# A change to a kernel

A Trainium2 kernel in raw Bass. Each change is traced through the code before it is run; then its result is given, and at the end why.

## The inputs

From the reference program:

~~~python
kernel_name = 'mk_adaln_d2_jaxref_r8_193ed4'
~~~

The reference program's inputs, by name, type and shape:

~~~text
L0_attn_x: float32 [4, 1024, 128]
L0_attn_Wk: float32 [128, 128]
L0_attn_bk: float32 [128]
L0_attn_Wv: float32 [128, 512]
L0_attn_bv: float32 [512]
L0_attn_Wf: float32 [512, 128]
L0_attn_bf: float32 [128]
L0_ffn_router_w: float32 [8, 128]
L0_ffn_router_bias: float32 [8]
L0_ffn_sw1: float32 [128, 256]
L0_ffn_sw3: float32 [128, 256]
L0_ffn_sw2: float32 [256, 128]
L0_ffn_ew1: float32 [8, 128, 128]
L0_ffn_ew2: float32 [8, 128, 128]
L0_c: float32 [4, 128]
L0_wmod: float32 [128, 768]
L1_attn_qkv_w: float32 [384, 128]
L1_attn_proj_w: float32 [128, 128]
L1_attn_proj_b: float32 [128]
L1_attn_curvature: float32 [1, 4, 1, 1]
L1_ffn_router_w: float32 [16, 128]
L1_ffn_bias: float32 [16]
L1_ffn_gate_w: float32 [16, 128, 128]
L1_ffn_up_w: float32 [16, 128, 128]
L1_ffn_down_w: float32 [16, 128, 128]
L1_ffn_sh_gate_w: float32 [128, 256]
L1_ffn_sh_up_w: float32 [128, 256]
L1_ffn_sh_down_w: float32 [256, 128]
L1_c: float32 [4, 128]
L1_wmod: float32 [128, 768]
~~~

## The kernel

This version passes the check below. Parts that the changes do not touch are left out, as marked.

~~~python
from contextlib import ExitStack
import numpy as np
import concourse.bass as bass
from concourse import mybir
P = 128
B, N, D = 4, 1024, 128
NT = N // P
CH = 512
NC = N // CH
HEADS, HD = 16, 8
UNITS = HEADS // 4
SLOTS = 3
# ... lines 13 to 32 left out
NS = len(STEPS)
PIECES = []
for _qb in range(NT):
# ... lines 36 to 64 left out
NOBODY = -1
# ... lines 66 to 74 left out
def score_jobs(l):
    steps = STD_UNITS[l] * NS
    jobs = [(False, 0, 0), (False, 0, 1)]
    for p in range(POSITIONS[l]):
        if p + 1 < steps:
            jobs += [(False, p + 1, 0), (False, p + 1, 1)]
        if l and hyp_at(p) != NOBODY:
            jobs.append((True, hyp_at(p), hyp_at(p) % 2))
    return jobs
JOBS = [score_jobs(l) for l in range(2)]
def output_order(l):
    outs = [(NS * u + 4 + 8 * c, u, c) for u in range(STD_UNITS[l]) for c in range(NC)]
    if l:
        outs += [(HYP_POS[2 * (4 + 8 * c) - 1] + 5, HYP_UNIT, c) for c in range(NC)]
    return sorted(outs)
OUTS = [output_order(l) for l in range(2)]
def side_plan(l, more):
    plan = {p: [] for p in range(-1, POSITIONS[l] + 1)}
    def pieces(u, first, last, chunks=BOTH):
        every = [("piece", what) for what in piece_groups(l, u, chunks)]
        cost = [64 + what[2] * PIECES[what[3]][2] for _, what in every]
        widths = [1 if l else STEPS[p % NS][3] for p in range(first, last + 1)]
        n, spent = 0, 0
        for i, p in enumerate(range(first, last + 1)):
            share = sum(cost) * sum(widths[:i + 1]) / sum(widths)
            while n < len(every) and (spent < share - 1e-6 or p == last):
                plan[p].append(every[n])
                spent += cost[n]
                n += 1
        plan[last].append(("maxima", (u, chunks)))
    if l == 0:
        pieces(0, -1, -1)
        plan[-1].append(("max", (0, BOTH)))
        if more:
            plan[0].append(("out", (0,)))
            plan[1].append(("out", (1,)))
        for u in range(1, UNITS):
            first = NS * (u - 1)
            pieces(u, first, first + NS - 4)
            plan[first + NS - 3].append(("max", (u, BOTH)))
    else:
        pieces(HYP_UNIT, -1, -1, (0,))
        plan[0].append(("max", (HYP_UNIT, (0,))))
        pieces(HYP_UNIT, 0, 6, (1,))
        pieces(1, 6, 9)
        plan[7].append(("maxima1", (HYP_UNIT, (1,))))
        plan[8].append(("maxima2", (HYP_UNIT, (1,))))
        plan[9].append(("max", (HYP_UNIT, (1,))))
        plan[10].append(("max", (1, BOTH)))
        pieces(2, 13, 21)
        plan[22].append(("max", (2, BOTH)))
        if more:
            for c in range(NC):
                plan[23].append(("xT", (c,)))
                plan[24 + c].append(("stats0", (c,)))
                plan[26 + c].append(("norm0", (c,)))
                plan[28 + c].append(("hT", (c,)))
                plan[30 + c].append(("kp", (c,)))
        for i, (p, u, c) in enumerate(OUTS[l]):
            plan[min(p + 2, POSITIONS[l])].append(("turn", (i, u, c)))
    n = 0
    for p in sorted(plan):
        items = []
        for kind, what in plan[p]:
            on_pe = kind not in ("maxima", "maxima1", "maxima2", "stats0", "norm0")
            items.append((kind, n if on_pe else None, what))
            n += on_pe
        plan[p] = items
    return plan
SIDE = {(l, more): side_plan(l, more) for l in range(2) for more in (False, True)}
def side_bank(g):
    return (6, 7)[g % 2]
def side_count(l, more, kind, what):
    side = SIDE[l, more]
    return [g for p in side for k, g, w_ in side[p] if (k, w_) == (kind, what)][0] + 1
class Guest:
    def __init__(self, parts):
        self.parts = parts
        self.place = next(parts, None)
# ... lines 154 to 164 stand in the diff
class Ffn:
    def __init__(self, name, experts, gated):
        self.name, self.experts, self.gated = name, experts, gated
        self.work = [("shared", f, c) for f in range(2) for c in range(NC)]
# ... lines 169 to 175 stand in the diff
def adaln_kernel(nc, ins, out):
    with ExitStack() as ctx:
        def sb(name, shape, dt=F32):
            return ctx.enter_context(nc.sbuf_tensor(name, shape, dt))
        def sem(name):
            s = ctx.enter_context(nc.semaphore(name))
            loop_sems.append(s)
            return s
        loop_sems = []
        ps = ctx.enter_context(nc.psum_tensor("ps", [P, 8, CH], F32))
        w = {}
        first_loads, late_loads = [], []
        def weight(name, shape, src, dt=F32):
            w[name] = sb("w_" + name, shape, dt)
            (first_loads if name in FIRST_WEIGHTS else late_loads).append((w[name][:], src))
        def blocks(a):
            return a.rearrange("(k p) m -> p k m", p=P)
        def experts(a):
            return a.rearrange("e p m -> p e m")
        weight("wk", [P, D], ins["Wk"])
        weight("wv", [P, 512], ins["Wv"])
        weight("wf", [P, 4, D], blocks(ins["Wf"]))
        weight("q", [P, D], ins["wq"])
        weight("qs", [P, D], ins["wqs"])
        weight("k", [P, D], ins["wk1"])
        weight("ks", [P, D], ins["wks"])
        weight("v", [P, D], ins["wv1"])
        weight("proj", [P, D], ins["proj"])
        for l, p in ((0, "L0"), (1, "L1")):
            e = FFN[l].experts
            weight(f"router{l}", [P, e], ins[p + "_router"])
            weight(f"rbias{l}", [P, e], ins[p + "_rbias"].rearrange("(a e) -> a e", a=1).broadcast_to([P, e]))
            weight(f"shg{l}", [P, 256], ins[p + "_shg"])
            weight(f"shu{l}", [P, 256], ins[p + "_shu"])
            weight(f"shd{l}", [P, 2, D], blocks(ins[p + "_shd"]))
            weight(f"gate{l}", [P, e, P], experts(ins[p + "_gate"]))
            if l:
                weight("up1", [P, e, P], experts(ins["L1_up"]))
            weight(f"down{l}", [P, e, D], experts(ins[p + "_down"]))
        weight("cols", [P, 16], ins["cols"])
        weight("tri", [P, 16, 16], ins["tri"].rearrange("(a e) f -> a e f", a=1).broadcast_to([P, 16, 16]))
        weight("after", [P, 16], ins["after"].rearrange("(a e) -> a e", a=1).broadcast_to([P, 16]))
        weight("ident", [P, P], ins["ident"])
        weight("heads8", [P, P], ins["heads8"])
        weight("hsel", [P, 4], ins["hsel"])
        weight("maskt", [P, P], ins["maskt"])
        weight("c", [P, 2 * B], ins["c"])
        cols = w["cols"]
        zeros = w["maskt"][:].bitcast(BF16)[:, 0:P]
        C_BK, C_BF, C_PB, C_QS, C_COS, C_BV = 0, 1, 2, 4, 5, 8
        identb = sb("identb", [P, P], BF16)
        maskqk = sb("maskqk", [P, P], BF16)
        ones32 = sb("ones32", [P, 32])
        consts = sb("consts", [P, 8])
        mod = sb("mod", [P, 2, 6, B])
        hyp = sb("hyp", [P, 8])
        curvb = sb("curvb", [P, 4])
        xTs = sb("xT", [P, 2, N])
        hTs = sb("hT", [P, 2, N])
        xin = sb("xin", [P, NT, D])
        xn = sb("xn", [P, NT, D])
        kT = sb("kT", [P, N])
        st = sb("st", [P, NT, 6])
        mv = sb("mv", [P, NT, 2])
        sd = sb("sd", [P, 2, NT])
        qop = sb("qop", [P, SLOTS, 4, N], BF16)
        kop = sb("kop", [P, SLOTS, 4, N], BF16)
        vt = sb("vt", [P, NT, HEADS * 32])
        pr = sb("pr", [P, 3, 4, CH])
        wb = sb("wb", [P, 2, 4, CH])
        osb = sb("osb", [P, 2, CH])
        rsb = sb("rsb", [P, 2, CH])
        on = sb("on", [P, UNITS, N])
        mx = sb("mx", [P, 2, 4, NT, 2])
        nm = sb("nm", [P, 2, 32])
        nr = sb("nr", [P, 3, 32])
        nmp = sb("nmp", [P, 96], BF16)
        mrow = sb("mrow", [96, P], BF16)
# ... lines 254 to 257 left out
        lg = osb[:].rearrange("p a b -> p (a b)").rearrange("p (i t e) -> p i t e", i=8, t=NT)
# ... lines 259 to 283 left out
        tp = on[:, 3, CH + 256:CH + 256 + 96].bitcast(BF16).rearrange("p (t s i h) -> p t s i h", t=NT, s=2, i=3)
        tp9 = on[:, 1, 0:288].bitcast(BF16).rearrange("p (t s r) -> p t s r", t=NT, s=2)
# ... lines 286 to 305 left out
        class Attn:
            def __init__(self, l):
                n = f"a{l}_"
                if l:
                    self.proj, self.proj_used = sem(n + "proj"), sem(n + "proj_used")
                self.parts = sem(n + "parts")
                self.stored = [sem(n + f"stored{i}") for i in range(2)]
                self.v = sem(n + "v")
                self.vps = sem(n + "vps")
                self.ops = [sem(n + f"ops{u}") for u in range(UNITS)]
                self.maxrow = [sem(n + f"maxrow{u}") for u in range(UNITS)]
                self.side = sem(n + "side")
                self.side_out = sem(n + "side_out")
                self.nmp = sem(n + "nmp")
                self.scores = sem(n + "scores")
                self.exps = sem(n + "exps")
                self.cut = sem(n + "cut")
                self.pv = sem(n + "pv")
                self.o_out = sem(n + "o_out")
                if l == 0:
                    self.s_out, self.rs = sem(n + "s_out"), sem(n + "rs")
                    self.on, self.gelu = sem(n + "on"), sem(n + "gelu")
                self.final = sem(n + "final")
                self.x = sem(n + "x")
        at = [Attn(0), Attn(1)]
        v_ones, tables = sem("v_ones"), sem("tables")
        gb_in = [sem(f"gb_in{r}") for r in range(4)]
        sq_ready, ss_ready, ss_cl = sem("sq_ready"), sem("ss_ready"), sem("ss_cl")
        norm_ready, factors, scaled = sem("norm_ready"), sem("factors"), sem("scaled")
        t_norms, t_col, t_sum, t_inv, t_chain, t_parts, t_ps, t_row, t_krow = (sem("t_" + n) for n in (
            "norms", "col", "sum", "inv", "chain", "parts", "ps", "row", "krow"))
        hyp_mx, hyp_s = sem("hyp_mx"), sem("hyp_s")
        hyp_stored = [sem(f"hyp_stored{i}") for i in range(2)]
        hm_stored, hm_in = sem("hm_stored"), [sem(f"hm_in{c}") for c in range(NC)]
        h_prod, h_arg, h_sq, h_root, h_sum, h_log, h_lin, h_score, h_sub, h_exp, h_cut, h_pv = (
            sem("h_" + n) for n in ("prod", "arg", "sq", "root", "sum", "log", "lin", "score", "sub", "exp", "cut",
                                    "pv"))
        y_turn, y_T = sem("y_turn"), sem("y_T")
        class FfnSems:
            def __init__(self, l):
                n = f"f{l}_"
                self.logits, self.score = sem(n + "logits"), sem(n + "score")
                self.parts, self.gps, self.gates = sem(n + "parts"), sem(n + "gps"), sem(n + "gates")
                self.up, self.act, self.hid, self.down = (
                    sem(n + "up"), sem(n + "act"), sem(n + "hid"), sem(n + "down"))
                self.shared, self.ucopy = sem(n + "shared"), sem(n + "ucopy")
                if l:
                    self.prod = sem(n + "prod")
                self.gstored = sem(n + "gstored")
                self.x = sem(n + "x")
        fs = [FfnSems(0), FfnSems(1)]
        x_for = [None, at[0].x, fs[0].x, None]
        def chunk(t, c):
            return t[:, c * CH:(c + 1) * CH]
        def tensor_program(pe, b):
            def turn_tiles(src, bank, done, first=None):
                for t in range(NT):
                    if first:
                        first(t)
                    mm = pe.transpose(ps[:, bank + t // 4, (t % 4) * P:(t % 4 + 1) * P], src(t), w["ident"][:])
                    if t % 4 == 3:
                        mm.then_inc(done, 1)
            def idle(bank, times):
                for _ in range(times):
                    pe.matmul(ps[:, bank, :], zeros, identb[:].unsqueeze(1).broadcast_to([P, 4, P]),
                              start=True, stop=True)
            def layer_norm(n, b):
                idle(4, (None, 3, 0, 14)[n])
                turn_tiles(lambda t: xT(b)[:, t * P:(t + 1) * P], 0, ln_tok[n],
                           (lambda t: pe.wait_ge(x_for[n], t // 4 + 1)) if n < 3 else None)
                idle(4, 9)
                turn_tiles(lambda t: xn[:, t, :], 2, ln_back[n],
                           lambda t: pe.wait_ge(ln_norm[n], t + 1))
            def project(wt, c, bank, done):
                pe.matmul(ps[:, bank, :], wt, chunk(hT(b), c), start=True, stop=True).then_inc(done, 1)
            def attention(l):
                a = at[l]
                more = b > 0 if l == 0 else b + 1 < B
                def count(kind, what):
# ... lines 385 to 393 stand in the diff
                    def rotated(i, c):
                        n0, n1 = (("q", "qs"), ("k", "ks"))[i]
                        if i:
                            pe.wait_ge(a.proj_used, c + 1)
                        else:
                            pe.wait_ge(h_ready[2], c + 1)
                        project(w[n0][:], c, 4 + c, a.proj)
                        project(w[n1][:], c, 6 + c, a.proj)
                    def head_sums(i, c):
                        pe.wait_ge(sq_ready, 2 * i + c + 1)
                        if i:
                            pe.wait_ge(a.proj_used, 3 + c)
                        pe.matmul(ps[:, (6 if i else 0) + c, :], w["heads8"][:], squares[i][:, c, :], start=True,
                                  stop=True).then_inc(ss_ready, 1)
                    def token_sums(i, c):
                        for t in range(4):
                            col = (i * NT + 4 * c + t) * 4
                            mm = pe.matmul(ps[:, 2, col:col + 4], squares[i][:, c, t * P:(t + 1) * P], w["hsel"][:],
                                           start=True, stop=True)
                        mm.then_inc(t_norms, 1)
                    rotated(0, 0)
                    rotated(0, 1)
                    rotated(1, 0)
                    head_sums(0, 0)
                    rotated(1, 1)
                    head_sums(0, 1)
                    token_sums(0, 0)
                    token_sums(0, 1)
                    head_sums(1, 0)
                    head_sums(1, 1)
                    token_sums(1, 0)
                    token_sums(1, 1)
                    for t in range(NT):
                        if t == 0:
                            pe.wait_ge(a.proj_used, 4)
                        mm = pe.matmul(ps[:, 4 + t // 4, (t % 4) * P:(t % 4 + 1) * P], hT(b)[:, t * P:(t + 1) * P],
                                       w["v"][:], start=True, stop=True)
                        if t % 4 == 3:
                            mm.then_inc(a.vps, 1)
                    pe.wait_ge(ss_cl, 2)
                    idle(0, 36)
                    pe.wait_ge(t_parts, 1)
                    for side in range(2):
                        if side:
                            pe.wait_ge(ss_cl, 4)
                        for t in range(NT):
                            mm = pe.matmul(ps[0:36, (6 if side else 2) + t // 4, (t % 4) * P:(t % 4 + 1) * P],
                                           tp9[:, t, side], identb[:], start=True, stop=True)
                        mm.then_inc(t_ps, 1)
                def side_job(kind, g, what):
                    if g == 0:
                        pe.wait_ge(a.v if l == 0 else a.proj_used, NT if l == 0 else 4)
                        if l == 0 and more:
                            pe.wait_ge(fs[1].gates, NC)
                    elif g >= 2:
                        pe.wait_ge(a.side_out, g - 1)
                    bank = side_bank(g)
                    if kind == "piece":
                        u, j0, heads, p = what
                        qb, k0, wd, _ = PIECES[p]
                        if (j0, p) == (0, 0):
                            if is_hyp(l, u):
                                idle(0, 22)
                            pe.wait_ge(a.ops[u], OPS_HYP if is_hyp(l, u) else OPS)
                        k = K_HYP if is_hyp(l, u) else PAIRS
                        diag = k0 + wd == (qb + 1) * P
                        for j in range(j0, j0 + heads):
                            o = ps[:, bank, (j - j0) * wd:(j - j0 + 1) * wd]
                            mm = pe.matmul(o, qop[0:k, slot(l, u), j, qb * P:(qb + 1) * P],
                                           kop[0:k, slot(l, u), j, k0:k0 + wd], start=True, stop=not diag)
                            if diag:
                                mm = pe.matmul(o[:, wd - P:wd], identb[:], maskqk[:], start=False, stop=True)
                    elif kind == "max":
                        pe.wait_ge(a.nmp, MAXES[l].index(what) + 1)
                        if is_hyp(l, what[0]):
                            mm = pe.transpose(ps[0:32, bank, 0:P], nm[:, nth(l, HYP_UNIT) % 2, :], w["ident"][:])
                        else:
                            mm = pe.matmul(ps[0:96, bank, 0:P], nmp[:], identb[:], start=True, stop=True)
                    elif kind == "out":
                        c = what[0]
                        pe.wait_ge(fs[1].x, c + 1)
# ... lines 475 to 499 left out
                def take_banks():
                    n = score_job[0]
                    score_job[0] += 1
                    if n == 0:
# ... lines 504 to 507 left out
                        elif b:
                            pe.wait_ge(fs[1].x, NC)
# ... lines 510 to 553 left out
                def values(g, extra):
# ... lines 555 to 562 left out
                    if kb == 0:
                        if g == 0:
                            pe.wait_ge(a.v, NT if l == 0 else 2)
# ... lines 566 to 574 left out
                        if l and j == 3:
                            mm.then_inc(a.pv, 1)
                    if l == 0:
                        for j in range(4):
                            mm = pe.matmul(ps[32 * j:32 * j + 32, 5, o0:o0 + wd], ones32[:],
                                           pr[:, g % 3, j, o0:o0 + wd], start=kb == 0, stop=last,
                                           tile_position=(0, 32 * j))
                        mm.then_inc(a.pv, 1)
                def hyp_values(k):
                    c, kb, q0, wd, diag = STEPS[k // 2]
                    o0 = q0 - c * CH
                    if diag:
                        pe.wait_ge(h_cut, hyp_diagonals(k + 1))
                    else:
                        pe.wait_ge(h_exp, k + 1)
                    if kb == 0 and c and k % 2 == 0:
                        pe.wait_ge(a.o_out, out_before(HYP_UNIT, c))
                    z = hyp_z(b, k)
                    for i in range(2):
                        j = 2 * (k % 2) + i
                        h = 4 * HYP_UNIT + j
                        mm = pe.matmul(ps[32 * j:32 * j + 32, 5, o0:o0 + wd], vt[:, kb, 32 * h:32 * h + 32],
                                       z[:, i], start=kb == 0, stop=kb == 4 * c + 3, tile_position=(0, 32 * j))
                    mm.then_inc(h_pv, 1)
                def jobs_at(p):
                    return [x for x in SIDE[l, more][p] if x[1] is not None]
                if l == 0:
                    yield from values_projection()
                    for kind, n, what in jobs_at(-1):
                        yield piece_place(n) if kind == "piece" else MAXIMA_AT
                        side_job(kind, n, what)
                    yield LAST + 1
                else:
                    for x in jobs_at(-1):
                        side_job(*x)
                steps = STD_UNITS[l] * NS
                scores(0, [])
                for p in range(POSITIONS[l] + 1):
                    extra = jobs_at(p)
                    if p + 1 < steps:
                        scores(p + 1, extra)
                    if p < steps:
                        values(p, extra)
                    if l and hyp_at(p - 4) != NOBODY:
                        hyp_values(hyp_at(p - 4))
                    for x in extra:
                        side_job(*x)
                    if l and hyp_at(p) != NOBODY:
                        hyp_scores(hyp_at(p))
                if l:
                    turns = [count("turn", (i, u, c)) for i, (_, u, c) in enumerate(OUTS[l])]
                    for t in range(NT):
                        pe.wait_ge(a.side_out, max(n for n, x in zip(turns, OUTS[l]) if x[2] == t // 4))
                        mm = pe.transpose(ps[:, t // 4, (t % 4) * P:(t % 4 + 1) * P], kT[:, t * P:(t + 1) * P],
                                          w["ident"][:])
                        if t % 4 == 3:
                            mm.then_inc(y_turn, 1)
                    for c in range(NC):
                        pe.wait_ge(y_T, c + 1)
                        pe.matmul(ps[:, 2 + c, :], w["proj"][:], chunk(hT(b), c), start=True,
                                  stop=True).then_inc(a.final, 1)
                else:
                    pe.wait_ge(a.exps, 2 * NS * UNITS)
                    idle(2, 13)
                    if b == 0:
                        pe.wait_ge(s_late, late)
                    for c in range(NC):
                        for u in range(UNITS):
                            pe.wait_ge(a.gelu, UNITS * c + u + 1)
                            mm = pe.matmul(ps[:, c, :], w["wf"][:, u, :], on[:, u, c * CH:(c + 1) * CH],
                                           start=u == 0, stop=u == UNITS - 1)
                        mm.then_inc(a.final, 1)
            def ffn(l, b, guest):
                f, g = FFN[l], fs[l]
                E, R = f.experts, len(f.gate_banks)
                for t in range(NT):
                    pe.wait_ge(h_ready[2 * l + 1], t // 4 + 1)
                    mm = pe.matmul(ps[:, 7, t * E:(t + 1) * E], hT(b)[:, t * P:(t + 1) * P], w[f"router{l}"][:],
                                   start=True, stop=True)
# ... lines 654 to 659 stand in the diff
                def up(i):
                    kind, e, c = f.work[i]
                    h = chunk(hT(b), c)
                    if i in f.gates_at:
                        gates(f.gates_at.index(i))
                    if i >= R:
                        pe.wait_ge(g.act, i - R + 1)
                    if 2 <= i < 2 * NC + 2:
                        pe.wait_ge(g.ucopy, i - 1)
                    elif i >= 2 and f.gated:
                        pe.wait_ge(g.prod, i - 1 - 2 * NC)
                    wt = w[f"shg{l}"][:, e * P:(e + 1) * P] if kind == "shared" else w[f"gate{l}"][:, e, :]
                    mm = pe.matmul(ps[:, f.gate_banks[i % R], :], wt, h, start=True, stop=True)
                    if kind == "shared" or f.gated:
                        wt = w[f"shu{l}"][:, e * P:(e + 1) * P] if kind == "shared" else w["up1"][:, e, :]
                        mm = pe.matmul(ps[:, 4 + i % 2, :], wt, h, start=True, stop=True)
                    mm.then_inc(g.up, 1)
                def down(i):
                    kind, e, c = f.work[i]
                    if kind == "shared":
                        pe.wait_ge(g.shared, i + 1)
                    else:
                        pe.wait_ge(g.hid, i + 1 - 2 * NC)
                    wt = w[f"shd{l}"][:, e, :] if kind == "shared" else w[f"down{l}"][:, e, :]
                    pe.matmul(ps[:, c, :], wt, fh[:, i % 3, :], start=i < NC,
                              stop=i == f.last[c]).then_inc(g.down, 1)
                up(0)
                up(1)
                for i in range(len(f.work)):
                    if i + 2 < len(f.work):
                        up(i + 2)
                    guest.until(i)
                    down(i)
            def alone(parts):
                Guest(parts).until(LAST + 1)
            nobody = Guest(iter(()))
            if b == B:
                layer_norm(3, b - 1)
                ffn(1, b - 1, nobody)
                turn_tiles(lambda t: xT(b - 1)[:, t * P:(t + 1) * P], 2, s_out_tok,
                           lambda t: pe.wait_ge(fs[1].x, t // 4 + 1))
                return
            first = Guest(attention(0))
            if b:
                layer_norm(3, b - 1)
                ffn(1, b - 1, first)
            first.until(LAST + 1)
            layer_norm(1, b)
            ffn(0, b, nobody)
            layer_norm(2, b)
            alone(attention(1))
        def scalar_program(act, b):
            chain = [0]
            def exp_tables():
                nc.scalar.preload_act_table_set("natural_log_exp_and_others")
            def link(i):
                chain[0] += 1
                i.then_inc(act_chain, 1)
                act.wait_ge(act_chain, chain[0])
            def layer_norm(n, b):
                l, j = n // 2, 3 * (n % 2)
                exp_tables()
                for c in range(NC):
                    act.wait_ge(ln_back[n], c + 1)
                    nc.scalar.activation(chunk(hT(b), c), ps[:, 2 + c, :], ACT.Identity,
                                         scale=mod[:, l, j + 1, b:b + 1],
                                         bias=mod[:, l, j, b:b + 1]).then_inc(h_ready[n], 1)
# ... lines 727 to 733 stand in the diff
                a = at[1]
                def square(i, c):
                    act.wait_ge(norm_ready, 2 * i + c + 1)
                    nc.scalar.activation(squares[i][:, c, :], chunk((on[:, 0, :], kT[:])[i], c),
                                         ACT.Square).then_inc(sq_ready, 1)
                def factor(i, c):
                    n = 2 * i + c
                    r = chunk(F[i], c)
                    act.wait_ge(ss_ready, n + 1)
                    nc.scalar.activation(r, ps[:, (6 if i else 0) + c, :], ACT.Relu,
                                         bias=consts[:, 5:6]).then_inc(ss_cl, 1)
                    act.wait_ge(ss_cl, n + 1)
                    link(nc.scalar.activation(r, r, ACT.Ln, bias=consts[:, 4:5]))
                    nc.scalar.activation(r, r, ACT.Exp, scale=consts[:, 6:7]).then_inc(factors, 1)
                square(0, 0)
                square(0, 1)
                factor(0, 0)
                square(1, 0)
                factor(0, 1)
                square(1, 1)
                factor(1, 0)
                act.wait_ge(t_norms, 4)
                nc.scalar.copy(tA, ps[:, 2, 0:64]).then_inc(t_col, 1)
                factor(1, 1)
                act.wait_ge(t_sum, 1)
                link(nc.scalar.activation(tR, tA, ACT.Ln))
                nc.scalar.activation(tR, tR, ACT.Exp, scale=-0.5).then_inc(t_inv, 1)
                act.wait_ge(v_ones, 1)
                for c in range(NC):
                    act.wait_ge(a.vps, c + 1)
                    for t in range(4):
                        ins_ = nc.scalar.copy(vt[:, 4 * c + t, :].rearrange("p (h e) -> p h e", e=32)[:, :, 0:HD],
                                              ps[:, 4 + c, t * P:(t + 1) * P].rearrange("p (h e) -> p h e", e=HD))
                    ins_.then_inc(a.v, 1)
                act.wait_ge(t_ps, 1)
                nc.scalar.copy(trow[0].rearrange("p (a b) -> p a b", a=2), ps[0:36, 2:4, :]).then_inc(t_row, 1)
                act.wait_ge(t_ps, 2)
                act.wait_ge(scaled, 2)
                nc.scalar.copy(trow[1].rearrange("p (a b) -> p a b", a=2), ps[0:36, 6:8, :]).then_inc(t_krow, 1)
            def attention(l):
                a = at[l]
                more = l == 1 and b + 1 < B
                if l == 0:
                    exp_tables()
                def std0(c):
                    y = sd[:, 0, 4 * c:4 * c + 4]
                    act.wait_ge(ln_var[0], c + 1)
                    link(nc.scalar.activation(y, mv[:, 4 * c:4 * c + 4, 1], ACT.Ln, bias=consts[:, 0:1]))
                    nc.scalar.activation(y, y, ACT.Exp, scale=-0.5).then_inc(ln_std[0], 1)
                def sums_out(u, c):
                    i = NC * u + c
                    act.wait_ge(a.pv, NS * u + 4 + 8 * c)
                    if i >= 2:
                        act.wait_ge(a.on, i - 1)
                    nc.scalar.activation(rsb[:, i % 2, :], ps[:, 5, :], ACT.Ln).then_inc(a.s_out, 1)
                    act.wait_ge(a.s_out, i + 1)
                    nc.scalar.activation(rsb[:, i % 2, :], rsb[:, i % 2, :], ACT.Exp, scale=-1.0).then_inc(a.rs, 1)
                def hyp_max_root(c):
                    z = nr[:, 0, :].rearrange("p (j q) -> p j q", q=NT)[:, :, 4 * c:4 * c + 4]
                    act.wait_ge(hyp_mx, 2 * c + 1)
                    link(nc.scalar.activation(z, z, ACT.Ln))
                    nc.scalar.activation(z, z, ACT.Exp, scale=0.5).then_inc(hyp_s, 1)
                def hyp_max(c):
                    z = nr[:, 0, :].rearrange("p (j q) -> p j q", q=NT)[:, :, 4 * c:4 * c + 4]
                    act.wait_ge(hyp_mx, 2 * c + 2)
                    link(nc.scalar.activation(z, z, ACT.Ln, bias=consts[:, 1:2]))
                    for j in range(4):
                        ins_ = nc.scalar.activation(z[:, j], z[:, j], ACT.Ln, scale=hyp[:, 4 + j:5 + j],
                                                    bias=consts[:, 2:3])
                    link(ins_)
                    nc.scalar.activation(z, z, ACT.Exp, scale=-1.0).then_inc(hyp_s, 1)
                def hyp_root(k):
                    z = hyp_z(b, k)
                    act.wait_ge(h_sq, k + 1)
                    link(nc.scalar.activation(z, z, ACT.Ln))
                    nc.scalar.activation(z, z, ACT.Exp, scale=0.5).then_inc(h_root, 1)
                def hyp_log(k):
                    z = hyp_z(b, k)
# ... lines 812 to 873 left out
            def ffn(l, guest):
                f, g = FFN[l], fs[l]
                E, R = f.experts, len(f.gate_banks)
                act.wait_ge(g.logits, 1)
                nc.scalar.activation(lg[:, 0, :, 0:E], ps[:, 7, 0:NT * E].rearrange("p (t e) -> p t e", e=E),
                                     ACT.Exp, scale=-1.0).then_inc(g.score, 1)
                for i, (kind, e, c) in enumerate(f.work):
                    if i in f.gates_at:
                        n = f.gates_at.index(i)
                        act.wait_ge(g.gps, n + 1)
                        nc.scalar.copy(gT[0:E, n, :], ps[0:E, 7, :]).then_inc(g.gates, 1)
# ... lines 885 to 895 left out
            first = Guest(values_out()) if b < B else nobody
            if b:
                layer_norm(3, b - 1)
                ffn(1, first)
            first.until(LAST)
            if b == B:
# ... lines 902 to 908 left out
        def vector_program(dve, b):
# ... lines 910 to 943 left out
            def operand_parts(l, first, p, src, r):
                done = at[l].parts
                nc.vector.tensor_copy(p[:, 0, :], src).then_inc(done, 1)
                dve.wait_ge(done, first + 1)
                link(nc.vector.tensor_tensor(r, src, p[:, 0, :], ALU.subtract))
                nc.vector.tensor_copy(p[:, 1, :], r).then_inc(done, 1)
                dve.wait_ge(done, first + 2)
                nc.vector.tensor_tensor(p[:, 2, :], r, p[:, 1, :], ALU.subtract).then_inc(done, 1)
                dve.wait_ge(done, first + 3)
            def prepare():
                a = at[1]
# ... lines 955 to 976 left out
            def attention(l):
                a = at[l]
                more = b > 0 if l == 0 else b + 1 < B
                def count(kind, what):
                    return side_count(l, more, kind, what)
                def maxima(u, chunks):
                    n, k = nth(l, u), len(max_heads(l, u))
                    lo, hi = 4 * chunks[0], 4 * chunks[-1] + 4
                    def of(t):
                        return t.rearrange("p (j q) -> p j q", q=NT)[:, :, lo:hi]
                    m3 = nm[:, n % 2, :].rearrange("p (j q) -> p j q", q=NT)
# ... lines 988 to 994 left out
                    if 1 in chunks:
                        ins_ = nc.vector.tensor_tensor(m3[:, 0:k, 4:NT], x2[:, 0:k, 4:NT, 0], x2[:, 0:k, 4:NT, 1],
# ... lines 997 to 1010 left out
                def of_hyp(t, c):
                    return t.rearrange("p (j q) -> p j q", q=NT)[:, :, 4 * c:4 * c + 4]
# ... lines 1013 to 1022 left out
                def side_job(kind, g, what):
# ... lines 1024 to 1084 left out
                    else:
# ... lines 1086 to 1090 left out
                        y = kT[:].rearrange("p (t u j e) -> p t u j e", t=NT, u=UNITS, j=4)
# ... lines 1092 to 1127 left out
                if l == 0:
                    yield -2
                    operand_parts(0, 0, parts0[:, 1], kin, kT[:])
                    yield -1
                    operand_parts(0, 3, parts0[:, 0], hT(b), kT[:])
                    for kind, n, what in SIDE[l, more][-1]:
                        yield piece_place(n) + 1 if kind == "piece" else MAXIMA_AT + (kind == "max")
                        side_job(kind, n, what)
                    yield LAST + 1
# ... lines 1137 to 1139 left out
                for p in range(POSITIONS[l] + 1):
# ... lines 1141 to 1146 left out
                    first = len(SIDE[l, more][p]) // 2 if shift != NOBODY else 99
                    for x in SIDE[l, more][p][:first]:
# ... lines 1149 to 1151 left out
                    for x in SIDE[l, more][p][first:]:
# ... lines 1153 to 1177 left out
                link(nc.vector.tensor_tensor(dst, dst, w["after"][:, 16 - E:16].unsqueeze(1).broadcast_to([P, T, E]),
                                             ALU.add))
                link(nc.vector.tensor_scalar(dst, dst, k - 0.5, None, ALU.is_lt))
            def route(l, c, stage):
                f, g = FFN[l], fs[l]
# ... lines 1183 to 1243 left out
            def ffn(l, b, guest):
                f, g = FFN[l], fs[l]
# ... lines 1246 to 1252 left out
                for i, (kind, e, c) in enumerate(f.work):
# ... lines 1254 to 1270 left out
                    if i - f.first[0] < 4:
                        route(l, 1, i - f.first[0])
# ... lines 1273 to 1275 left out
                guest.until(LAST)
                update(1)
            nobody = Guest(iter(()))
            first = Guest(attention(0)) if b < B else nobody
            if b:
                layer_norm(3)
                first.until(-2)
                ffn(1, b - 1, first)
            first.until(LAST + 1)
            if b < B:
# ... lines 1286 to 1291 left out
                Guest(attention(1)).until(LAST + 1)
# ... lines 1293 to 1297 left out
        def pool_program(pool, b):
            chain = [0]
            def products(l):
                f, g = FFN[l], fs[l]
# ... lines 1302 to 1315 left out
            def cut(l, g):
                c, kb, q0, wd, diag = STEPS[g % NS]
                if diag:
                    past = pr[:, g % 3, :, q0 - c * CH:q0 - c * CH + P]
                    pool.wait_ge(at[l].exps, 2 * (g + 1))
                    nc.gpsimd.affine_select(past, past, [[0, 4], [1, P]], ALU.is_ge, 0.0, base=0,
                                            channel_multiplier=-1).then_inc(at[l].cut, 1)
# ... lines 1323 to 1328 left out
            def scale_out(u, c):
                i = NC * u + c
                pool.wait_ge(at[0].o_out, i + 1)
                pool.wait_ge(at[0].rs, i + 1)
                nc.gpsimd.tensor_tensor(on[:, u, c * CH:(c + 1) * CH], osb[:, i % 2, :], rsb[:, i % 2, :],
                                        ALU.mult).then_inc(at[0].on, 1)
# ... lines 1335 to 1343 left out
            def geometry():
# ... lines 1345 to 1361 left out
                link(nc.gpsimd.tensor_tensor(tq, tq, curvb[:].unsqueeze(1).broadcast_to([P, NT, 4]), ALU.mult))
                def by_tile(x):
                    return x.rearrange("p (s t h) -> p t s h", s=2, t=NT)
# ... lines 1365 to 1370 left out
                for i in range(3):
                    nc.gpsimd.tensor_copy(q9[:, :, i], tp[:, :, 0])
                    ins_ = nc.gpsimd.tensor_copy(k9[:, :, i], tp[:, :, 1, i].unsqueeze(2).broadcast_to([P, NT, 3, 4]))
# ... lines 1374 to 1377 left out
            if b == B:
# ... lines 1379 to 1386 left out
            pool.wait_ge(at[0].pv, NS * UNITS)
# ... lines 1388 to 1408 left out
        def sync_program(sp, b):
            def load_rows(l, u, side, i):
                heads = slice(4 * u, 4 * u + 4)
                if side:
                    src = kparts[l, :, :, heads, :].rearrange("i d h n -> (i d) (h n)").unsqueeze(1)
                    sp.dma_start(kop[0:PAIRS, slot(l, u), :, :].rearrange("p h n -> p (h n)"),
                                 src.broadcast_to([3 * HD, 3, 4 * N])).then_inc(at[l].ops[u], 16)
                else:
                    src = qparts[l, :, :, heads, :].rearrange("d i h n -> (d i) (h n)")
                    sp.dma_start(qop[24 * i:24 * i + 24, slot(l, u), :, :].rearrange("p h n -> p (h n)"),
                                 src).then_inc(at[l].ops[u], 16)
# ... lines 1420 to 1427 left out
            def store_hyp(side):
                for i in range(3):
                    sp.wait_ge(at[1].parts, 3 * side + i + 1)
                    store_heads(1, side, i, slice(12, 16)).then_inc(hyp_stored[side], 16)
            def load_geometry():
                for op, rows, ready in ((qop, trow[0], t_row), (kop, trow[1], t_krow)):
                    sp.wait_ge(ready, 1)
                    sp.dma_start(op[TROW:TROW + 9, slot(1, HYP_UNIT), :, :], rows).then_inc(at[1].ops[HYP_UNIT], 16)
            def store_parts(l, side, first, p):
                for i in range(3):
                    sp.wait_ge(at[l].parts, first + i + 1)
                    dst = kparts[l, i] if side else qparts[l, :, i]
                    sp.dma_start(dst.rearrange("d h n -> h d n"), p[:, i]).then_inc(at[l].stored[side], 16)
            def gate_rows(l, guest):
                f, g = FFN[l], fs[l]
                guest.until(-2)
                for c in range(NC):
                    sp.wait_ge(g.gates, c + 1)
# ... lines 1446 to 1454 left out
            def operands0():
                yield -2
                store_parts(0, 1, 0, parts0[:, 1])
                yield 3
                store_parts(0, 0, 3, parts0[:, 0])
                sp.wait_ge(at[0].stored[1], 48)
                load_rows(0, 0, 1, 0)
                yield 5
                sp.wait_ge(at[0].stored[0], 48)
                for i in range(3):
                    load_rows(0, 0, 0, i)
                for n in range(2 * LOADS):
                    yield LOADS_FROM + 3 * n // 2
                    load_rows(0, 1 + n // LOADS, n % LOADS // 3, n % 3)
                if b + 1 < B:
                    sp.dma_start(xin[:], ins["x"][b + 1].rearrange("(t p) d -> p t d", p=P)).then_inc(x_in, 16)
            def send_maxima(l, more, u, chunks):
                sp.wait_ge(at[l].side_out, side_count(l, more, "max", (u, chunks)))
                for i in range(3):
                    r = MAXROW + i
                    sp.dma_start(qop[r:r + 1, slot(l, u), :, :].rearrange("p j (q n) -> p (j q) n", n=P),
                                 mrow[32 * i:32 * i + 32, :]).then_inc(at[l].maxrow[u], 16)
            def store_out():
                for c in range(NC):
                    sp.wait_ge(at[0].side_out, side_count(0, True, "out", (c,)))
                    sp.dma_start(out[b - 1, c * CH:(c + 1) * CH, :].rearrange("(t p) d -> p t d", p=P),
                                 xn[:, 4 * c:4 * c + 4, :]).then_inc(x_done, 16)
            def spread_hyp_maxima(c):
                sp.wait_ge(at[1].side_out, side_count(1, b + 1 < B, "max", (HYP_UNIT, (c,))))
# ... lines 1484 to 1488 left out
            if b == B:
# ... lines 1490 to 1496 left out
            first = Guest(operands0())
            if b:
                gate_rows(1, first)
            first.until(LAST)
# ... lines 1501 to 1507 left out
            sp.wait_ge(at[0].pv, NS)
# ... lines 1509 to 1511 left out
            sp.wait_ge(at[0].x, NC)
            sp.dma_start(cos, ins["cos"]).then_inc(tables, 16)
            sp.dma_start(qop[MAXROW:MAXROW + 3, slot(1, HYP_UNIT), :, :], ins["onerow"]).then_inc(
                at[1].ops[HYP_UNIT], 16)
# ... lines 1516 to 1525 left out
            for side in range(2):
                for i in range(3):
                    store_heads(1, side, i, slice(0, 12)).then_inc(at[1].stored[side], 16)
            for u in (0, 1):
                for side in range(2):
                    if u == 0:
                        sp.wait_ge(at[1].stored[side], 48)
# ... lines 1533 to 1536 left out
            send_maxima(1, b + 1 < B, 1, BOTH)
            sp.wait_ge(at[1].pv, NS)
            load_unit(1, 2)
            send_maxima(1, b + 1 < B, 2, BOTH)
# ... lines 1541 to 1551 left out
        with nc.Block() as block:
# ... lines 1553 to 1573 left out
            def _(act):
# ... lines 1575 to 1590 left out
                for c in range(NC):
                    act.wait_ge(at[1].proj, c + 1)
                    nc.scalar.activation(chunk(kin, c), ps[:, 4 + c, :], ACT.Identity, bias=cols[:, C_BK:C_BK + 1])
            @block.tensor
            def _(pe):
                pe.wait_ge(s_first, firsts)
                pe.wait_ge(x_in, 16)
                for t in range(NT):
# ... lines 1599 to 1603 left out
                for l in range(2):
                    for j in range(6):
                        mm = pe.matmul(ps[:, 6 + l, B * j:B * j + B], wmod[l][:, j * D:(j + 1) * D],
                                       w["c"][:, l * B:(l + 1) * B], start=True, stop=True)
                    mm.then_inc(s_mm, 1)
                for t in range(NT):
# ... lines 1610 to 1613 left out
                for c in range(NC):
                    pe.wait_ge(h_ready[1], c + 1)
                    pe.matmul(ps[:, 4 + c, :], w["wk"][:], chunk(hT(0), c), start=True, stop=True).then_inc(
                        at[1].proj, 1)
            @block.vector
            def _(dve):
# ... lines 1620 to 1624 left out
                def modulation(l):
                    dve.wait_ge(s_mm, l + 1)
                    m = mod[:, l].rearrange("p j b -> p (j b)")
                    link(nc.vector.tensor_copy(m, ps[:, 6 + l, 0:6 * B]))
# ... lines 1629 to 1631 left out
                def gate_sign(l):
                    for j in (2, 5):
                        g = mod[:, l, j]
                        link(nc.vector.tensor_scalar(nr[:, 0, 0:B], g, 0.0, 2.0, ALU.is_ge, ALU.mult))
                        link(nc.vector.tensor_scalar(nr[:, 1, 0:B], nr[:, 0, 0:B], -1.0, None, ALU.add))
                        link(nc.vector.tensor_scalar(nr[:, 2, 0:B], g, -1.0, None, ALU.mult))
                        link(nc.vector.tensor_tensor(nr[:, 0, 0:B], nr[:, 2, 0:B], g, ALU.max))
                        link(nc.vector.scalar_tensor_tensor(out=g, in0=nr[:, 0, 0:B], scalar=0.25,
                                                               in1=nr[:, 1, 0:B], op0=ALU.max, op1=ALU.mult))
# ... lines 1641 to 1645 left out
                for t in range(NT):
                    ins_ = nc.vector.bn_stats(st[:, t, :], xin[:, t, :])
                link(ins_)
                for t in range(NT):
# ... lines 1650 to 1658 left out
                for t in range(NT):
# ... lines 1660 to 1670 left out
        for b in range(B + 1):
# ... lines 1672 to 1688 left out
def kernel(**inputs):
# ... lines 1690 to 1746 left out
    out = nc.dram_tensor("out_x", (B, N, D), F32, kind="ExternalOutput").ap()
# ... lines 1748 to 1750 left out
~~~

## The check

Each version is built for the chip and then run in the instruction-level simulator with its race detector on. The run must end, and the outputs must be finite and agree with the reference within bounds. A version can fail by a data race, a semaphore race, a deadlock, NaN or inf, wrong values, a read of memory that it has not written, or a refusal by the build. The simulator fills memory that was never written with NaN and refuses most reads of bytes that still belong to an earlier tile. The race detector takes semaphore waits and drains, with what follows from them, as order. Queue order serves between TensorE's matmuls and transposes, except in the row-tile case below; on another engine it does not order a compute instruction's write after an earlier compute instruction's read, whatever the distance. It also counts as data races, when nothing orders them, two engines on one PSUM bank and 32-partition quadrant, reads included; two matmuls from different row tiles of one tiling mode into one bank and quadrant; and two Pool instructions in which different Q7 cores both read or both write the same 16 partitions, the cores being counted from each operand's start partition. A wait on an engine's compute instruction covers its earlier compute instructions. Most reads of SBUF or PSUM bytes last written under another tensor's name are refused, padding included.

## Change 1, to the kernel above

~~~diff
--- before.py
+++ after.py
@@ -154,11 +154,10 @@
     def until(self, place):
         while self.place is not None and self.place <= place:
             self.place = next(self.parts, None)
-V_FROM, PIECES_FROM, LOADS_FROM, LAST = 0, 9, 6, 99
-def v_banks(b):
-    return 1 if b else 2
+V_AT, V_OUT_AT, PIECES_FROM, LOADS_FROM, LAST = 3, 5, 9, 6, 99
+V_BANKS = 2
 def v_bank(b, t):
-    return 6 if b else 4 + t % 2
+    return (6 if b else 4) + t % 2
 def piece_place(n):
     return PIECES_FROM + n // 2
 MAXIMA_AT = piece_place(len(piece_groups(0, 0, BOTH)) - 1) + 2
@@ -169,7 +168,7 @@
         self.work += [("expert", e, c) for c in range(NC) for e in range(experts)]
         self.first = [2 * NC + experts * c for c in range(NC)]
         self.last = [2 * NC + experts * (c + 1) - 1 for c in range(NC)]
-        self.gates_at = [self.first[0] - 1, self.first[0] + 6]
+        self.gates_at = [self.first[0], self.first[0] + 6]
         self.gate_banks = (2, 3) if gated else (2, 3, 6)
 FFN = [Ffn("f0", 8, False), Ffn("f1", 16, True)]
 FIRST_WEIGHTS = ("ident", "c", "cols", "maskt", "wk", "wv")
@@ -385,9 +384,11 @@
                     return side_count(l, more, kind, what)
                 def values_projection():
                     for t in range(NT):
-                        yield V_FROM + t
-                        if t >= v_banks(b):
-                            pe.wait_ge(a.v, t - v_banks(b) + 1)
+                        yield V_AT
+                        if t >= V_BANKS:
+                            pe.wait_ge(a.v, t - V_BANKS + 1)
+                        if b and t == 1:
+                            pe.wait_ge(fs[1].gates, 1)
                         pe.matmul(ps[:, v_bank(b, t), :], hT(b)[:, t * P:(t + 1) * P], w["wv"][:],
                                   start=True, stop=True).then_inc(a.vps, 1)
                 if l:
@@ -654,6 +655,8 @@
                 mm.then_inc(g.logits, 1)
                 def gates(c):
                     pe.wait_ge(g.parts, c + 1)
+                    if l and c and b + 1 < B:
+                        pe.wait_ge(at[0].v, NT)
                     for t in range(4):
                         mm = pe.transpose(ps[0:E, 7, t * P:(t + 1) * P], lg[:, 3, 4 * c + t, 0:E], w["ident"][:])
                     mm.then_inc(g.gps, 1)
@@ -727,7 +730,7 @@
             def values_out():
                 a = at[0]
                 for t in range(NT):
-                    yield V_FROM + t + 1
+                    yield V_OUT_AT
                     act.wait_ge(a.vps, t + 1)
                     nc.scalar.copy(vt[:, t, :], ps[:, v_bank(b, t), :]).then_inc(a.v, 1)
             def prepare():
~~~

### Trace

1. The hunks in order.
 - Constants: `V_AT` 3 and `V_OUT_AT` 5 replace `V_FROM`. `V_BANKS` is 2 for every batch. `v_bank` becomes 6/7 for b>0 and stays 4/5 for b=0.
 - `gates_at[0]` moves from `first[0] - 1` (3) to `first[0]` (4), for both Ffn objects.
 - `values_projection` (TensorE): all eight tiles run at place 3. The slot wait is `t - V_BANKS + 1`. A wait on `fs[1].gates` is added at t=1 when b>0.
 - `gates` (TensorE): a wait on `at[0].v` for NT is added when `l and c and b + 1 < B`.
 - `values_out` (ScalarE): all eight copies run at place 5, PSUM banks 6/7 to `vt`.

2. b=0 first. `v_bank(0, t)` is 4 + t%2, and the wait for t=2 is `a.v` ≥ 1, up to ≥ 6 at t=7. The old `v_banks(0)` was 2 with the same banks. No ffn precedes, so `first.until(LAST + 1)` runs everything in sequence, and `if b and t == 1` is false. The V sequence for b=0 is unchanged.

3. TensorE for b=1, in `ffn(1, 0, first)`: E=16, R=2, 36 work items, `first` = [4, 20], `gates_at` = [4, 10]. The queue holds up(0), up(1). Loop 0 issues up(2) and down(0); loop 1 up(3) and down(1). Loop 2 issues up(4), which calls gates(0) first, then down(2). Loop 3 issues up(5), then `guest.until(3)` gives the eight V matmuls, then down(3). Loop 8 issues up(10), preceded by gates(1).

4. Does gates(0) still reach ScalarE in time? ScalarE meets `if i in f.gates_at` at i=4, waits `g.gps` ≥ 1, copies `ps[0:E, 7, :]` and increments `g.gates`. TensorE issued gates(0) before the matmuls of up(4), so ScalarE needs nothing issued later. Both sides take the index from the same list. gates(0) waits `g.parts` ≥ 1; it now asks one item later than before, which gives the routing more room. The Vector lines that produce `parts` are left out.

5. Bank 7 is the new V bank. Who used it before t=1? The router matmuls wrote logits there, and ScalarE read them in the `ACT.Exp` that increments `g.score`. Then gates(0) wrote four transposes, read by ScalarE's copy to `gT`. The t=1 matmul follows `pe.wait_ge(fs[1].gates, 1)`, which covers that copy and the earlier ScalarE Exp. TensorE's own earlier writes precede in its queue; the Trainium skill's PSUM page says matmuls complete in program order. The write after the reads is thus held by a semaphore.

6. Is value 1 of `fs[1].gates` the right increment? In outer batch b the semaphore belongs to `ffn(1, b-1, ...)`, run in the same outer trip. The first increment is n=0 (chunk 0). `sem()` appends it to `loop_sems`; the clearing lines are left out, but the existing side job already waits on the same semaphore for NC within the same trip, consistent with per-trip counts.

7. Slot reuse within V. t=0 goes to bank 6, t=1 to bank 7. t=2 (bank 6) waits `a.v` ≥ 1, that is copy 0 done. t=3 (bank 7) waits ≥ 2, copy 1. t=7 (bank 7) waits ≥ 6, copy 5, which read bank 7. Copy t waits `a.vps` ≥ t+1. While ScalarE reads bank 6, TensorE may write bank 7; different banks, hence no collision.

8. Bank 6 at t=0: ffn(1) uses 0/1 (down), 2/3 (gate), 4/5 (up) and 7, and `layer_norm` uses 0 to 4. Bank 6 carried V before, even at an earlier place, so the later t=0 has no new neighbour.

9. Bank 7 after V: the copies of t=5 and t=7 read it, and gates(1) at up(10) writes it. The new `pe.wait_ge(at[0].v, NT)` needs all 8 copies. The parameter b of `ffn` is the outer b-1, so the condition is outer b < B, exactly when a guest exists. For outer b=4 the inner b is 3, 3+1<4 is false, and no wait is made for V that never comes. For l=0 the `l` test drops it, and V is over by then.

10. The side pieces begin at place 9 with g=0 in bank 6, g=1 in bank 7. `side_job` at g==0 waits `a.v` ≥ NT and `fs[1].gates` ≥ NC, so both banks are free of V and gate readers. TensorE at loop 9 has issued up(11), and ScalarE's second gates copy at item 10 needs only up(10).

11. Can it lock? TensorE in loop 3 stops at t=2 until ScalarE reaches place 5. ScalarE there needs items up to 5: up(5) is already issued, and its own waits are `g.act` ≥ 4 and `g.ucopy` ≥ 4, concerning items 0 to 3. Copies of t=0 and t=1 need vps 1 and 2; t=1 needs `gates` 1, which ScalarE gave at i=4. No circle appears there.

12. Could ScalarE's item 4 or 5 depend on down(3), which sits behind the V matmuls? `fh` has three slots (`i % 3`): item 4 takes slot 1 after down(1), item 5 takes slot 2 after down(2). Both were issued in loops 1 and 2. down(2) waits `g.shared` ≥ 3, for shared item 2, which needs up(2) only. Item 6 would have needed up(6), but place 5 does not reach item 6. ScalarE's middle lines, where `guest.until` stands, are left out; with the call either before or after item 5's work the count holds.

13. Do the expert products need something held back? Item 4 needs gate rows sent by SP after `gates` ≥ 1; that comes at ScalarE's i=4, ahead of place 5. On TensorE `g.prod` is waited first by up(6), in loop 4, after V. The SP, Pool and Vector bodies are partly hidden, but none of their shown waits reads `a.v` before V.

14. gates(1) waits `a.v` ≥ 8 at loop 8. ScalarE finishes V at place 5, and TensorE issues all eight matmuls in loop 3, before loop 4. This wait is always satisfiable.

15. FFN0 with `gates_at[0]` = 4: R=3, banks 2, 3, 6, so up(4) uses bank 3 and the gates use bank 7. ScalarE waits `gps` at i=4 as TensorE issues gates(0) before up(4)'s matmuls. up(4) itself waits `g.act` ≥ 2 and `g.ucopy` ≥ 3, both earlier items. No ring.

16. `vt` is written later than before, by the same engine. The first reads, `values` at g==0, wait `a.v` ≥ NT. `hT(b)` as moving source is read later; could it be overwritten in between? layer_norm(1, b) writes it on ScalarE, whose `first.until(LAST)` has already seen all vps increments. The matmul operands, fp32 weights and PSUM destinations are as before, 512 fp32 in one bank.

17. Forecast. No fault follows from the shown lines. The riskiest new access is V t=1 in bank 7 amid the gate transposes; `pe.wait_ge(fs[1].gates, 1)` closes it before, and `pe.wait_ge(at[0].v, NT)` closes it after. The remaining doubt is a deadlock through hidden ScalarE, Vector or Pool waits around item 5, where the slack is exactly used up. A pass is expected.

Verdict before the run: it passes the check (chance of passing: 83 in 100).

### Result

The version passed the check. It also gave the right result on a Trainium2 chip.

## Why change 1 passed

A near version deadlocked:

~~~text
DeadlockException: Deadlock detected!
simulate(): machine quiescent with 14 timeline(s) still parked — deadlock:
  Core 0: PE is stuck at I-24558 (Matmult, kernel.py:661): a0_v (Sem133) is 0 and must be >= 8. Everything found on this core that adds to it has run; ACT I-21277 (TensorCopy, kernel.py:735) is the last in program order.
  Core 0: ACT is stuck at I-24781 (TensorCopy, kernel.py:887): f1_gps (Sem240) is 1 and must be >= 2. PE I-24561 (Matmult, kernel.py:661) would add 1, but comes 3 instructions after I-24558, where PE is stuck.
[cut]
~~~

From that version to this one:

~~~diff
--- before.py
+++ after.py
@@ -656,5 +656,5 @@
                 def gates(c):
                     pe.wait_ge(g.parts, c + 1)
-                    if l and c and b < B:
+                    if l and c and b + 1 < B:
                         pe.wait_ge(at[0].v, NT)
                     for t in range(4):
~~~

The place most easily broken is the second `gates` call of `ffn(1, ...)`. Bank 7 has then held value tiles that ScalarE copies, and `pe.wait_ge(at[0].v, NT)` is put before the transposes. It may stand only where a guest exists to raise `at[0].v`.

Inside `ffn(1, ...)`, `b` is the caller's `b - 1`. The tail trip, outer `b == B` = 4, calls `ffn(1, b - 1, nobody)`, so inner `b` is 3. With `b + 1 < B`, 4 < 4 is false and the wait is skipped. In the trips with a guest, inner `b` is 0, 1 or 2 and the wait is made.

The near version asked `b < B`: 3 < 4 is true in the tail, where no `values_out` runs. The message fits: PE stands at "a0_v (Sem133) is 0 and must be >= 8", and everything that adds to it has run. The value 0 is likely a per-trip clear, whose lines are left out. ACT waits for `f1_gps` 2, which PE would raise 3 instructions later. The rule comes from the code and the message: a wait on a semaphore with a per-trip clear needs an increment in its own trip. The message names no trip, but the two guards differ only at inner `b` 3, so it is the tail trip that stuck.

The trace in hindsight. The forecast was right. Step 9 decided it: inner `b` 3 gives 3+1<4 false, the very case in which the near version locked.

Step 16 is false at "`vt` is written later than before". The copies moved from places 1 to 8 to place 5: t=0 to 3 are later, t=4 is unchanged, t=5 to 7 are earlier. Its conclusion survives, because the first read still waits `a.v` ≥ NT and the first copy comes later than it did. Step 16 is also false at "`hT(b)` as moving source is read later": `hT(b)` is the first operand of the matmul, the stationary one, and its reads moved from places 0 to 7 to place 3, so those of t=4 to 7 are earlier. Its "PSUM destinations are as before" is false for b>0, where the odd tiles moved from bank 6 to bank 7, as steps 1 and 5 say.

Steps 4, 6, 12 and 13 rested partly on left-out lines. The passing run settles in the simulator the lock that step 17 left open around item 5, and the chip run gave the right result.

To carry over. When a wait is added in a function shared by full trips and a tail trip, translate its guard into the caller's trip index and check that an increment exists in every trip where the guard holds.
